# A change to a kernel

A Trainium2 kernel in raw Bass. Each change is traced through the code before it is run; then its result is given, and at the end why.

## The inputs

From the reference program:

~~~python
kernel_name = 'mk_decoder_postln_d1_seqx_r8_6a964c'
~~~

The reference program's inputs, by name, type and shape:

~~~text
x: float32 [4, 256, 256]
fside_BxS2xS2_0: float32 [4, 256, 256]
ctx_1024: float32 [4, 256, 128]
L0_attn_Lambda_unconstrained_re: float32 [32]
L0_attn_Lambda_im: float32 [32]
L0_attn_B_re: float32 [32, 256]
L0_attn_B_im: float32 [32, 256]
L0_attn_C_re: float32 [256, 32]
L0_attn_C_im: float32 [256, 32]
L0_attn_D: float32 [256]
L0_attn_log_Delta: float32 [64]
L0_ffn_gate_up_proj: float32 [8, 352, 256]
L0_ffn_down_proj: float32 [8, 256, 176]
L0_ffn_router_w: float32 [8, 256]
~~~

## The kernel

This version passes the check below. Parts that the changes do not touch are left out, as marked.

~~~python
from contextlib import ExitStack
import math
import concourse.bass as bass
from concourse import mybir
F32 = mybir.dt.float32
F32R = mybir.dt.float32r
BF16 = mybir.dt.bfloat16
I32 = mybir.dt.int32
U32 = mybir.dt.uint32
ALU = mybir.AluOpType
ACT = mybir.ActivationFunctionType
AX = mybir.AxisListType
P = 128
B = 4
S = 256
D = 256
TT = S // P
DC = D // P
# ... lines 19 to 21 left out
E = 8
H = 176
GU = 2 * H
EH = E * H
HC = EH // P
GUW = E + E * GU
SLOTS = TT * E
BANKS = 3
# ... lines 30 to 40 left out
assert EH % P == 0 and TT * E + GU <= 512
def decoder_block(nc, x, xT, wT, dwT, bT, c1, c2, params, d_rows, guT, dpT, out):
    with ExitStack() as ctx:
        def sb(name, shape, dt=F32):
            return ctx.enter_context(nc.sbuf_tensor(name, shape, dt))
        def sem(name):
            return ctx.enter_context(nc.semaphore(name))
        ps_gu = ctx.enter_context(nc.psum_tensor("ps_gu", [P, BANKS, 512], F32))
# ... lines 49 to 53 left out
        u_tok = sb("u_tok", [P, TT, D])
        u_feat = sb("u_feat", [P, DC, S])
        w_feat = sb("w_feat", [P, DC, 2 * I2])
        dw_feat = sb("dw_feat", [P, D])
        bt = sb("bt", [P, DC, P])
        c1_raw, c2_raw = sb("c1_raw", [P, D]), sb("c2_raw", [P, D])
        cw1, cw2 = sb("cw1", [P, D]), sb("cw2", [P, D])
        d_raw, d_plus1 = sb("d_raw", [P, D]), sb("d_plus1", [P, D])
# ... lines 62 to 64 left out
        dp_raw = sb("dp_raw", [P, HC, D])
        dp_hi, dp_lo = sb("dp_hi", [P, HC, D], F32R), sb("dp_lo", [P, HC, D], F32R)
        ident, ones = sb("ident", [P, P]), sb("ones", [P, P])
        times = sb("times", [P, S])
        expert_no = sb("expert_no", [P, E])
# ... lines 70 to 80 left out
        u_res = sb("u_res", [P, TT, D])
        s1, x1 = sb("s1", [P, TT, D]), sb("x1", [P, TT, D])
# ... lines 83 to 88 left out
        xq_r, wq_r = sb("xq_r", [P, TT, D]), sb("wq_r", [P, 2, D])
# ... lines 90 to 95 left out
        as2, dws2 = sb("as2", [P, S]), sb("dws2", [P, D])
        qmax2, qsc2, qinv2 = sb("qmax2", [P, 4]), sb("qsc2", [P, 4]), sb("qinv2", [P, 4])
        aq_r, dq_r = sb("aq_r", [P, TT, I2]), sb("dq_r", [P, DC, I2])
        aq, dq = sb("aq", [P, S], BF16), sb("dq", [P, D], BF16)
        diag2 = sb("diag2", [P, 2, P])
        scale_rows2 = sb("scale_rows2", [P, D])
# ... lines 102 to 113 stand in the diff
        hid_hi, hid_lo = sb("hid_hi", [P, HC, P], F32R), sb("hid_lo", [P, HC, P], F32R)
        s3, y3 = sb("s3", [P, D]), sb("y3", [P, TT, D])
        st3, mv3, rs3 = sb("st3", [P, 6]), sb("mv3", [P, 2]), sb("rs3", [P, 2])
        l_par, l_bt, l_c, l_d, l_gu, l_dp = (sem(n) for n in ("l_par", "l_bt", "l_c", "l_d", "l_gu", "l_dp"))
        l_uf, l_ut, l_w, l_dw = (sem(n) for n in ("l_uf", "l_ut", "l_w", "l_dw"))
        consts_ready, cw_ready, weights_hi, weights_lo = (
            sem(n) for n in ("consts_ready", "cw_ready", "weights_hi", "weights_lo"))
        delta_ready, ln_ready, decay_log_ready, decay_ready, cycles_ready, trig_ready, table_ready = (
            sem(n) for n in ("delta_ready", "ln_ready", "decay_log_ready", "decay_ready", "cycles_ready",
                             "trig_ready", "table_ready"))
        dve_chain, act_chain, pool_chain = sem("dve_chain"), sem("act_chain"), sem("pool_chain")
        guh_ready = sem("guh_ready")
        (p_done, z_ready, zc_ready, zs_ready, y_done, ures_ready, var1_ready, rstd1_ready, x1_ready, x1T_done,
         w_max_done, ratio_ready, smooth_ready, xs_ready, ws_ready, xsT_done, wsT_done, qsc_ready, diag_ready,
         xqr_ready, wqr_ready, xqT_done, wqT_done, xq_ready, wq_ready, h_done, rows_done, rows_ready,
# ... lines 129 to 142 stand in the diff
        moe_done, moe_read, var3_ready, rstd3_ready, y3_ready = (
            sem(n) for n in ("moe_done", "moe_read", "var3_ready", "rstd3_ready", "y3_ready"))
        stored = [sem("stored0"), sem("stored1")]
        NG = len(GROUPS)
        def first(b):
            return isinstance(b, int) and b == 0
# ... lines 149 to 196 left out
        def _(pe):
# ... lines 198 to 201 left out
            def gate_up(b, k):
                t, e = divmod(k, E)
                if k == 0:
                    pe.wait_ge(x2hi_ready, b + 1)
                    pe.wait_ge(x2lo_ready, b + 1)
                    if first(b):
                        pe.wait_ge(weights_hi, 1)
                        pe.wait_ge(weights_lo, 2)
                if k >= BANKS:
                    pe.wait_ge(hid_ready, b * SLOTS + k - BANKS + 1)
                lo = 0 if k == 0 else E
                for c in range(DC):
                    tok, col = slice(t * P, (t + 1) * P), slice(lo + e * GU, E + (e + 1) * GU)
                    last = split_matmul(ps_gu[:, k % BANKS, lo:E + GU], x2_hi[:, c, tok], x2_lo[:, c, tok],
                                        gu_hi[:, c, col], gu_lo[:, c, col], c == 0, c == DC - 1)
                if k == 0:
                    for c in range(DC):
                        tok = slice(P, TT * P)
                        last = split_matmul(ps_gu[:, 0, E + GU:E + GU + E], x2_hi[:, c, tok], x2_lo[:, c, tok],
                                            gu_hi[:, c, 0:E], gu_lo[:, c, 0:E], c == 0, c == DC - 1)
                last.then_inc(gu_done, 1)
            def hid_transpose(b, t, g):
                lo, hi = GROUPS[g]
                pe.wait_ge(hid_ready, b * SLOTS + t * E + EXPERTS_OF_GROUP[g])
# ... lines 226 to 232 left out
            def down(b, t, g):
# ... lines 234 to 237 left out
                for c in range(lo, hi):
                    last = split_matmul(ps_out[:, 0:D], hid_hi[:, c], hid_lo[:, c], dp_hi[:, c], dp_lo[:, c],
# ... lines 240 to 248 left out
            def row_broadcast(dst, dg, done):
                for i in range(2):
                    last = pe.matmul(dst[:, i * P:(i + 1) * P], ones[:], dg[:, i], start=True, stop=True)
                last.then_inc(done, 1)
            def state_in(b):
                pe.wait_ge(l_uf, 16 * (b + 1))
                for c in range(DC):
                    last = pe.matmul(ps_s[:, 0:S], bt[:, c], u_feat[:, c], start=(c == 0), stop=(c == DC - 1))
                last.then_inc(p_done, 1)
            def state_out(b):
                pe.wait_ge(zc_ready, b + 1)
                pe.wait_ge(zs_ready, b + 1)
                for t in range(TT):
                    pe.matmul(ps_s[:, t * D:(t + 1) * D], zc[:, t * P:(t + 1) * P], cw1[:], start=True, stop=False)
                    last = pe.matmul(ps_s[:, t * D:(t + 1) * D], zs[:, t * P:(t + 1) * P], cw2[:],
                                     start=False, stop=True)
                last.then_inc(y_done, 1)
            def x1_transpose(b):
                pe.wait_ge(x1_ready, b + 1)
                transpose_to(ps_s, blocks(x1, TT, DC), x1T_done)
            def smooth_transpose(b):
                pe.wait_ge(xs_ready, b + 1)
                transpose_to(ps_b, blocks(xs, DC, TT), xsT_done)
                pe.wait_ge(ws_ready, b + 1)
                transpose_to(ps_a, blocks(ws, DC, 2), wsT_done)
            def quant_transpose(b):
                pe.wait_ge(xqr_ready, b + 1)
                transpose_to(ps_b, blocks(xq_r, TT, DC), xqT_done)
                pe.wait_ge(wqr_ready, b + 1)
                transpose_to(ps_a, blocks(wq_r, 2, DC), wqT_done)
            def expert_in(b):
# ... lines 280 to 288 left out
            def smooth2_transpose(b):
                pe.wait_ge(as2_ready, b + 1)
                transpose_to(ps_a, [as2[:, t * P:(t + 1) * P] for t in range(TT)], as2T_done)
                transpose_to(ps_b, [dws2[:, c * P:(c + 1) * P] for c in range(DC)], dws2T_done)
            def quant2_transpose(b):
                pe.wait_ge(aqr_ready, b + 1)
                transpose_to(ps_a, [aq_r[:, t] for t in range(TT)], aqT_done)
                pe.wait_ge(dqr_ready, b + 1)
                transpose_to(ps_b, [dq_r[:, c] for c in range(DC)], dqT_done)
            def expert_out(b):
                pe.wait_ge(aq_ready, b + 1)
                pe.wait_ge(dq_ready, b + 1)
                for t in range(TT):
                    last = pe.matmul(ps_a[:, t * D:(t + 1) * D], aq[:, t * P:(t + 1) * P], dq[:],
                                     start=True, stop=True)
                last.then_inc(out2_done, 1)
                pe.wait_ge(diag2_ready, b + 1)
                row_broadcast(ps_b, diag2, rows2_done)
            def x2_transpose(b):
# ... lines 308 to 355 stand in the diff
                    down(m, 1, 1)
# ... lines 357 to 362 stand in the diff
            pe.wait_ge(consts_ready, 1)
            state_in(0)
# ... lines 365 to 370 stand in the diff
            body(B - 2, B - 1, None)
            body(B - 1, None, None)
        @block.scalar
        def _(act):
            steps = [0]
            def then(ins):
                steps[0] += 1
                ins.then_inc(act_chain, 1)
                act.wait_ge(act_chain, steps[0])
            def silu(b, k):
                act.wait_ge(gu_done, b * SLOTS + k + 1)
                act.activation(sil[:, k % BANKS], ps_gu[:, k % BANKS, E:E + H], ACT.Silu).then_inc(sil_ready, 1)
            def hid_hi_copy(b, t, g):
                lo, hi = GROUPS[g]
                act.wait_ge(hidT_done, b * TT * NG + t * NG + g + 1)
                act.activation(hid_hi[:, lo:hi], ps_tr[:, 0:(hi - lo) * P].rearrange("p (c m) -> p c m", m=P),
                               ACT.Copy).then_inc(hid_hi_ready, 1)
            def smooth_x(b):
                act.wait_ge(smooth_ready, b + 1)
                for c in range(DC):
                    last = act.activation(xs[:, c], ps_s[:, c * S:(c + 1) * S], ACT.Copy,
                                          scale=smooth[:, 1, c:c + 1])
                last.then_inc(xs_ready, 1)
            def smooth_w(b):
                for c in range(DC):
                    last = act.activation(ws[:, c], w_feat[:, c], ACT.Copy, scale=smooth[:, 0, c:c + 1])
                last.then_inc(ws_ready, 1)
            def quant_x(b):
                act.wait_ge(qsc_ready, b + 1)
                for t in range(TT):
                    last = act.activation(xq_r[:, t], ps_b[:, t * D:(t + 1) * D], ACT.Identity,
                                          scale=qinv[:, t:t + 1], bias=round_bias[:])
                last.then_inc(xqr_ready, 1)
            def unround(b):
                act.wait_ge(xqT_done, b + 1)
                act.activation(xq[:], ps_b[:].rearrange("p (c s) -> p c s", c=DC), ACT.Identity,
                               bias=unround_bias[:]).then_inc(xq_ready, 1)
                act.wait_ge(wqT_done, b + 1)
                act.activation(wq[:], ps_a[:].rearrange("p (c s) -> p c s", c=DC), ACT.Identity,
                               bias=unround_bias[:]).then_inc(wq_ready, 1)
            def rows_copy(b):
                act.wait_ge(rows_done, b + 1)
                act.activation(scale_rows[:], ps_a[:, 0:S], ACT.Copy).then_inc(rows_ready, 1)
            def expert_silu(b):
                act.wait_ge(gate_ready, b + 1)
                act.activation(sgate[:], gate[:], ACT.Silu).then_inc(sgate_ready, 1)
            def quant_a(b):
                act.wait_ge(qsc2_ready, b + 1)
                for t in range(TT):
                    last = act.activation(aq_r[:, t], ps_a[:, t * I2:(t + 1) * I2], ACT.Identity,
                                          scale=qinv2[:, t:t + 1], bias=round_bias[:])
                last.then_inc(aqr_ready, 1)
            def unround2(b):
                act.wait_ge(aqT_done, b + 1)
                act.activation(aq[:], ps_a[:, 0:S], ACT.Identity, bias=unround_bias[:]).then_inc(aq_ready, 1)
                act.wait_ge(dqT_done, b + 1)
                act.activation(dq[:], ps_b[:, 0:D], ACT.Identity, bias=unround_bias[:]).then_inc(dq_ready, 1)
            def rows2_copy(b):
                act.wait_ge(rows2_done, b + 1)
                act.activation(scale_rows2[:], ps_b[:, 0:D], ACT.Copy).then_inc(rows2_ready, 1)
            def x2_hi_copy(b):
                act.wait_ge(x2T_done, b + 1)
                if not first(b):
                    act.wait_ge(gu_done, b * SLOTS)
                act.activation(x2_hi[:], ps_b[:].rearrange("p (c s) -> p c s", c=DC),
                               ACT.Copy).then_inc(x2hi_ready, 1)
            def gap_tanh(b):
# ... lines 438 to 470 stand in the diff
                if b is not None:
                    x2_hi_copy(b)
                if m is not None:
# ... lines 474 to 482 stand in the diff
            act.activation(sv[:, 2:3], sv[:, 1:2], ACT.Ln, bias=1.0).then_inc(ln_ready, 1)
            act.wait_ge(cycles_ready, 1)
            act.activation(cos_t[:], cyc[:, 5], ACT.Sin, scale=TWO_PI)
            act.activation(sin_t[:], cyc[:, 4], ACT.Sin, scale=TWO_PI).then_inc(trig_ready, 1)
            act.wait_ge(l_gu, 16)
            for c in range(DC):
                act.activation(gu_hi[:, c], gu_raw[:, c], ACT.Copy).then_inc(guh_ready, 1)
            smooth_x(0)
            smooth_w(0)
            act.wait_ge(l_dp, 16)
            act.activation(dp_hi[:], dp_raw[:], ACT.Copy).then_inc(weights_hi, 1)
            quant_x(0)
            unround(0)
            rows_copy(0)
            expert_silu(0)
# ... lines 498 to 507 stand in the diff
            body(B - 1, None, None)
        @block.gpsimd
        def _(pool):
            steps = [0]
            def then(ins):
                steps[0] += 1
                ins.then_inc(pool_chain, 1)
                pool.wait_ge(pool_chain, steps[0])
# ... lines 516 to 518 left out
            def residual(b):
                pool.wait_ge(l_ut, 16 * (b + 1))
                if not first(b):
# ... lines 522 to 528 left out
            def rstd(n, var_ready, mv, rs, ready):
                pool.wait_ge(var_ready, n)
                then(pool.tensor_tensor(rs[:, 0], mv[:, :, 1], ln_eps[:], ALU.add))
                pool.tensor_tensor(rs[:, 1], rs[:, 0], minus_half[:], ALU.pow).then_inc(ready, 1)
            def smoothing(b):
                pool.wait_ge(ratio_ready, b + 1)
                for i in range(2):
                    last = pool.tensor_tensor(smooth[:, i], ratio[:], half_pair[:, i], ALU.pow)
                last.then_inc(smooth_ready, 1)
            def smoothing2(b):
                pool.wait_ge(ratio2_ready, b + 1)
                for i in range(2):
                    last = pool.tensor_tensor(smooth2[:, i:i + 1], ratio2[:], half_pair[:, i, 0:1], ALU.pow)
                last.then_inc(smooth2_ready, 1)
            def diagonals(n, sc_ready, sc, dg, ready):
                pool.wait_ge(sc_ready, n)
# ... lines 545 to 550 stand in the diff
                    pool.wait_ge(moe_read, TT * b)
                pool.tensor_tensor(x2_res[:], x2[:], ones[:, 0:1].broadcast_to([P, TT, D]),
                                   ALU.mult).then_inc(x2res_ready, 1)
            def rstd_out(b, t):
                pool.wait_ge(var3_ready, b * TT + t + 1)
                then(pool.tensor_tensor(rs3[:, 0:1], mv3[:, 1:2], ln_eps[:, 0:1], ALU.add))
                pool.tensor_tensor(rs3[:, 1:2], rs3[:, 0:1], minus_half[:, 0:1], ALU.pow).then_inc(rstd3_ready, 1)
            def body(m, b, s):
# ... lines 559 to 562 left out
                if s is not None:
                    zs_product(s)
                if b is not None:
                    smoothing2(b)
                if s is not None:
# ... lines 568 to 579 stand in the diff
                    keep_x2(b)
            pool.memset(euler[:], EULER)
            pool.memset(minus_half[:], -0.5)
            pool.memset(ln_eps[:], LN_EPS)
            pool.memset(half_pair[:, 0], 0.5)
# ... lines 585 to 587 left out
            then(pool.memset(ones[:], 1.0))
# ... lines 589 to 595 left out
            pool.iota(expert_no[:], [[1, E]], base=0, channel_multiplier=0, allow_small_or_imprecise_dtypes=True)
# ... lines 597 to 605 left out
            then(pool.tensor_scalar(d_plus1[:], d_raw[:], 1.0, 1.0, ALU.mult, ALU.add))
            pool.wait_ge(l_c, 32)
            pool.tensor_scalar(cw1[:], c1_raw[:], signs[:, 0:1], 1.0, ALU.mult, ALU.mult)
            pool.tensor_scalar(cw2[:], c2_raw[:], -2.0, 1.0, ALU.mult, ALU.mult).then_inc(cw_ready, 1)
            residual(0)
            zs_product(0)
            rstd(1, var1_ready, mv1, rs1, rstd1_ready)
# ... lines 613 to 618 stand in the diff
            down_lo(0, 3)
            zs_product(1)
            down_lo(3, 5)
            smoothing2(0)
# ... lines 623 to 631 stand in the diff
                body(b - 1, b, b + 1)
                restart()
            body(B - 2, B - 1, None)
            body(B - 1, None, None)
        @block.vector
        def _(dve):
            steps = [0]
            def then(ins):
                steps[0] += 1
                ins.then_inc(dve_chain, 1)
                dve.wait_ge(dve_chain, steps[0])
# ... lines 643 to 645 left out
            def hidden(b, k):
                t, e = divmod(k, E)
                dve.wait_ge(sil_ready, b * SLOTS + k + 1)
# ... lines 649 to 651 left out
                dve.scalar_tensor_tensor(hid[:, e * H:(e + 1) * H], sil[:, k % BANKS], combine[:, t, e:e + 1],
                                         ps_gu[:, k % BANKS, E + H:E + GU], ALU.mult, ALU.mult).then_inc(hid_ready, 1)
            def hid_lo_sub(b, t, g):
                lo, hi = GROUPS[g]
                dve.wait_ge(hid_hi_ready, b * TT * NG + t * NG + g + 1)
                dve.tensor_tensor(hid_lo[:, lo:hi], ps_tr[:, 0:(hi - lo) * P].rearrange("p (c m) -> p c m", m=P),
                                  hid_hi[:, lo:hi], ALU.subtract).then_inc(hid_lo_ready, 1)
            def moe_sum(b, t):
                dve.wait_ge(moe_done, b * TT + t + 1)
                dve.wait_ge(x2res_ready, b + 1)
                ins = dve.tensor_tensor(s3[:], ps_out[:, 0:D], x2_res[:, t], ALU.add)
# ... lines 663 to 666 left out
            def moe_norm(b, t):
                dve.wait_ge(rstd3_ready, b * TT + t + 1)
                if not first(b):
                    dve.wait_ge(stored[t], 16 * b)
                dve.tensor_scalar(y3[:, t], s3[:], mv3[:, 0:1], rs3[:, 1:2], ALU.subtract,
                                  ALU.mult).then_inc(y3_ready, 1)
            def weight_max(b):
                dve.wait_ge(l_w, 16 * (b + 1))
                dve.tensor_reduce(amax_w[:, 0:DC], w_feat[:], AX.X, ALU.max, apply_absolute_value=True)
            def weight_max2(b):
                dve.wait_ge(l_dw, 16 * (b + 1))
                then(dve.tensor_reduce(amax_w[:, DC:DC + 1], dw_feat[:], AX.X, ALU.max, apply_absolute_value=True))
                then(dve.tensor_scalar(amax_w[:], amax_w[:], Q_EPS, None, ALU.max))
                then(dve.reciprocal(rec_w[:], amax_w[:]))
            def state_scan(b):
                dve.wait_ge(p_done, b + 1)
                then(dve.tensor_tensor(v_in[:], ps_s[:, 0:S], table[:], ALU.mult))
                if not first(b):
                    dve.wait_ge(zs_ready, b)
                dve.tensor_tensor_scan(z[:], sv[:, 7:8].broadcast_to([P, S]), v_in[:], 0.0, ALU.mult,
                                       ALU.add).then_inc(z_ready, 1)
# ... lines 688 to 695 left out
                last.then_inc(ready, 1)
            def state_sum(b):
                dve.wait_ge(y_done, b + 1)
                dve.wait_ge(ures_ready, b + 1)
                then(dve.tensor_tensor(s1[:], ps_s[:].rearrange("p (t d) -> p t d", t=TT), u_res[:], ALU.add))
# ... lines 701 to 706 stand in the diff
                last.then_inc(x1_ready, 1)
            def smooth_ratio(b):
                dve.wait_ge(x1T_done, b + 1)
                then(dve.tensor_reduce(amax_x[:], ps_s[:].rearrange("p (c s) -> p c s", c=DC), AX.X, ALU.max,
                                       apply_absolute_value=True))
                then(dve.scalar_tensor_tensor(ratio[:], amax_x[:], Q_EPS, rec_w[:, 0:DC], ALU.max, ALU.mult))
                dve.tensor_scalar(ratio[:], ratio[:], Q_EPS * Q_EPS, None, ALU.max).then_inc(ratio_ready, 1)
            def quant_scales(b):
# ... lines 715 to 722 left out
            def quant_w(b):
                dve.wait_ge(qsc_ready, b + 1)
                for h in range(2):
                    last = dve.tensor_scalar(wq_r[:, h], ps_a[:, h * D:(h + 1) * D], qinv[:, 2 + h:3 + h], ROUND,
                                             ALU.mult, ALU.add)
                last.then_inc(wqr_ready, 1)
            def gate_up_scale(b):
                dve.wait_ge(h_done, b + 1)
                dve.wait_ge(rows_ready, b + 1)
                dve.scalar_tensor_tensor(gate[:], ps_b[:, 0:S], qsc[:, 2:3], scale_rows[:], ALU.mult,
                                         ALU.mult).then_inc(gate_ready, 1)
                then(dve.scalar_tensor_tensor(up[:], ps_b[:, S:2 * S], qsc[:, 3:4], scale_rows[:], ALU.mult,
                                              ALU.mult))
            def expert_act(b):
                dve.wait_ge(sgate_ready, b + 1)
                then(dve.tensor_tensor(act2[:], sgate[:], up[:], ALU.mult))
                then(dve.tensor_reduce(amax_a[:], act2[:], AX.X, ALU.max, apply_absolute_value=True))
                then(dve.scalar_tensor_tensor(ratio2[:], amax_a[:], Q_EPS, rec_w[:, DC:DC + 1], ALU.max, ALU.mult))
                dve.tensor_scalar(ratio2[:], ratio2[:], Q_EPS * Q_EPS, None, ALU.max).then_inc(ratio2_ready, 1)
            def smooth2_both(b):
                dve.wait_ge(smooth2_ready, b + 1)
                dve.tensor_scalar(as2[:], act2[:], smooth2[:, 1:2], None, ALU.mult)
                dve.tensor_scalar(dws2[:], dw_feat[:], smooth2[:, 0:1], None, ALU.mult).then_inc(as2_ready, 1)
            def quant_scales2(b):
# ... lines 747 to 750 left out
                then(dve.tensor_reduce(qmax2[:, 2:4], ps_b[:, 0:D].rearrange("p (t d) -> p t d", t=2), AX.X,
# ... lines 752 to 755 left out
                for c in range(DC):
                    last = dve.tensor_scalar(dq_r[:, c], ps_b[:, c * I2:(c + 1) * I2], qinv2[:, 2 + c:3 + c],
                                             ROUND, ALU.mult, ALU.add)
                last.then_inc(dqr_ready, 1)
            def expert_sum(b):
                dve.wait_ge(out2_done, b + 1)
                dve.wait_ge(rows2_ready, b + 1)
                for t in range(TT):
# ... lines 764 to 770 stand in the diff
            def x2_norm(b):
                dve.wait_ge(rstd2_ready, b + 1)
                if not first(b):
                    dve.wait_ge(x2res_ready, b)
                for t in range(TT):
                    last = dve.tensor_scalar(x2[:, t], s2[:, t], mv2[:, t, 0:1], rs2[:, 1, t:t + 1],
                                             ALU.subtract, ALU.mult)
                last.then_inc(x2_ready, 1)
            def x2_lo_sub(b):
                dve.wait_ge(x2hi_ready, b + 1)
                dve.tensor_tensor(x2_lo[:], ps_b[:].rearrange("p (c s) -> p c s", c=DC), x2_hi[:],
# ... lines 782 to 852 stand in the diff
                if b is not None:
                    x2_lo_sub(b)
# ... lines 855 to 868 stand in the diff
            def tables():
                x_re, lam_im = par[:, 0:1], par[:, 1:2]
                delta, decay = column(3), column(7)
                dve.wait_ge(delta_ready, 1)
                then(dve.tensor_scalar(column(8), lam_im, delta, 1.0 / (2 * math.pi), ALU.mult, ALU.mult))
                then(dve.tensor_scalar(column(9), column(8), ROUND, ROUND, ALU.add, ALU.subtract))
                then(dve.tensor_tensor(column(10), column(8), column(9), ALU.subtract))
                then(dve.tensor_scalar(column(11), column(10), ROUND13, ROUND13, ALU.add, ALU.subtract))
                then(dve.tensor_tensor(column(12), column(10), column(11), ALU.subtract))
                dve.wait_ge(consts_ready, 1)
                then(dve.tensor_scalar(cyc[:, 0], times[:], column(11), None, ALU.mult))
                then(dve.tensor_scalar(cyc[:, 1], cyc[:, 0], ROUND, ROUND, ALU.add, ALU.subtract))
                then(dve.tensor_tensor(cyc[:, 2], cyc[:, 0], cyc[:, 1], ALU.subtract))
                then(dve.scalar_tensor_tensor(cyc[:, 3], times[:], column(12), cyc[:, 2], ALU.mult, ALU.add))
                dve.tensor_scalar(cyc[:, 0], cyc[:, 3], ROUND, ROUND, ALU.add, ALU.subtract)
                then(dve.tensor_scalar(cyc[:, 1], cyc[:, 3], 0.25, None, ALU.add))
                dve.tensor_tensor(cyc[:, 4], cyc[:, 3], cyc[:, 0], ALU.subtract)
                then(dve.tensor_scalar(cyc[:, 2], cyc[:, 1], ROUND, ROUND, ALU.add, ALU.subtract))
                dve.tensor_tensor(cyc[:, 5], cyc[:, 1], cyc[:, 2], ALU.subtract).then_inc(cycles_ready, 1)
                dve.wait_ge(ln_ready, 1)
                then(dve.tensor_scalar(column(4), x_re, 0.0, column(2), ALU.max, ALU.add))
                then(dve.tensor_scalar(column(5), column(4), SSM_EPS, NEG_BIAS, ALU.add, ALU.add))
                dve.tensor_scalar(column(6), column(5), delta, -1.0, ALU.mult, ALU.mult).then_inc(decay_log_ready, 1)
                then(dve.tensor_tensor(column(13), lam_im, lam_im, ALU.mult))
                then(dve.scalar_tensor_tensor(column(14), column(5), column(5), column(13), ALU.mult, ALU.add))
# ... lines 894 to 901 left out
                dve.tensor_scalar(column(20), column(18), c_1, column(16), ALU.mult, ALU.subtract)
                then(dve.tensor_scalar(column(21), column(19), c_1, column(17), ALU.mult, ALU.subtract))
                dve.scalar_tensor_tensor(column(22), column(19), s_1, column(20), ALU.mult, ALU.add)
                then(dve.scalar_tensor_tensor(column(23), column(18), s_1, column(21), ALU.mult, ALU.subtract))
                dve.tensor_tensor(column(24), column(22), signs[:, 1:2], ALU.mult)
                then(dve.tensor_tensor(column(25), column(22), signs[:, 2:3], ALU.mult))
                dve.scalar_tensor_tensor(column(26), column(23), signs[:, 2:3], column(24), ALU.mult, ALU.add)
                then(dve.scalar_tensor_tensor(column(27), column(23), signs[:, 1:2], column(25), ALU.mult,
                                              ALU.subtract))
                then(dve.tensor_scalar(table_t[:], cos_t[:], column(26), None, ALU.mult))
                then(dve.scalar_tensor_tensor(table[:], sin_t[:], column(27), table_t[:], ALU.mult, ALU.add))
            def gate_up_lo(i):
# ... lines 914 to 916 left out
                return dve.tensor_tensor(gu_lo[:, c, cols], gu_raw[:, c, cols], gu_hi[:, c, cols], ALU.subtract)
            tables()
            weight_max(0)
            weight_max2(0)
            state_scan(0)
            gate_up_lo(0)
            state_sum(0)
            x1_norm(0)
            smooth_ratio(0)
            gate_up_lo(1)
            quant_scales(0)
            quant_w(0)
            weight_max(1)
            state_scan(1)
# ... lines 931 to 949 stand in the diff
                restart()
            body(B - 2, B - 1, None)
            body(B - 1, None, None)
def kernel(x, fside_BxS2xS2_0, ctx_1024, L0_attn_Lambda_unconstrained_re, L0_attn_Lambda_im, L0_attn_B_re,
# ... lines 954 to 963 left out
    gate_up = np.asarray(L0_ffn_gate_up_proj).reshape(E * GU, D)
    arrays = {
# ... lines 966 to 974 left out
        "guT": np.concatenate([np.asarray(L0_ffn_router_w), gate_up], axis=0).T,
        "dpT": np.asarray(L0_ffn_down_proj).transpose(0, 2, 1).reshape(EH, D),
# ... lines 977 to 983 left out
    args["out"] = nc.dram_tensor("out", (B, S, D), F32, kind="ExternalOutput").ap()
# ... lines 985 to 987 left out
~~~

## The check

Each version is built for the chip and then run in the instruction-level simulator with its race detector on. The run must end, and the outputs must be finite and agree with the reference within bounds. A version can fail by a data race, a semaphore race, a deadlock, NaN or inf, wrong values, a read of memory that it has not written, or a refusal by the build. The simulator fills memory that was never written with NaN and refuses most reads of bytes that still belong to an earlier tile.

## Change 1, to the kernel above

~~~diff
--- before.py
+++ after.py
@@ -102,12 +102,12 @@
         y2, s2, x2 = sb("y2", [P, TT, D]), sb("s2", [P, TT, D]), sb("x2", [P, TT, D])
         st2, mv2, rs2 = sb("st2", [P, TT, 6]), sb("mv2", [P, TT, 2]), sb("rs2", [P, 2, TT])
         x2_hi, x2_lo = sb("x2_hi", [P, DC, S], F32R), sb("x2_lo", [P, DC, S], F32R)
-        x2_res = sb("x2_res", [P, TT, D])
-        logits, top = sb("logits", [P, TT, E]), sb("top", [P, TT, 8])
+        x1_res, x2_res = sb("x1_res", [P, TT, D]), sb("x2_res", [P, TT, D])
+        top = sb("top", [P, TT, 8])
         top_at, top_no = sb("top_at", [P, TT, 8], U32), sb("top_no", [P, TT, 2])
         gap, half_tanh = sb("gap", [P, TT]), sb("half_tanh", [P, TT])
-        share = sb("share", [P, 2, TT])
-        one_hot = sb("one_hot", [P, TT, E])
+        one_hot = sb("one_hot", [P, 2, TT, E])
+        both, apart = sb("both", [P, TT, E]), sb("apart", [P, TT, E])
         combine = sb("combine", [P, TT, E])
         sil = sb("sil", [P, BANKS, H])
         hid = sb("hid", [P, EH])
@@ -129,14 +129,14 @@
          gate_ready, sgate_ready, ratio2_ready, smooth2_ready, as2_ready, as2T_done, dws2T_done, qsc2_ready,
          diag2_ready, aqr_ready, dqr_ready, aqT_done, dqT_done, aq_ready, dq_ready, out2_done, rows2_done,
          rows2_ready, var2_ready, rstd2_ready, x2_ready, x2T_done, x2hi_ready, x2lo_ready, x2res_ready,
-         sum2_ready, gap_ready, tanh_ready) = (sem(n) for n in (
+         sum2_ready, x1res_ready, gap_ready, tanh_ready) = (sem(n) for n in (
              "p_done z_ready zc_ready zs_ready y_done ures_ready var1_ready rstd1_ready x1_ready x1T_done "
              "w_max_done ratio_ready smooth_ready xs_ready ws_ready xsT_done wsT_done qsc_ready diag_ready "
              "xqr_ready wqr_ready xqT_done wqT_done xq_ready wq_ready h_done rows_done rows_ready "
              "gate_ready sgate_ready ratio2_ready smooth2_ready as2_ready as2T_done dws2T_done qsc2_ready "
              "diag2_ready aqr_ready dqr_ready aqT_done dqT_done aq_ready dq_ready out2_done rows2_done "
              "rows2_ready var2_ready rstd2_ready x2_ready x2T_done x2hi_ready x2lo_ready x2res_ready "
-             "sum2_ready gap_ready tanh_ready").split())
+             "sum2_ready x1res_ready gap_ready tanh_ready").split())
         gu_done, sil_ready, hid_ready = sem("gu_done"), sem("sil_ready"), sem("hid_ready")
         hidT_done, hid_hi_ready, hid_lo_ready = (
             sem(n) for n in ("hidT_done", "hid_hi_ready", "hid_lo_ready"))
@@ -308,48 +308,39 @@
                 pe.wait_ge(x2_ready, b + 1)
                 transpose_to(ps_b, blocks(x2, TT, DC), x2T_done)
             def body(m, b, s):
-                for k in range(SLOTS):
+                for k in range(1, SLOTS):
                     if m is not None:
-                        if k > 0:
-                            gate_up(m, k)
-                        if k == 4:
-                            hid_transpose(m, 0, 0)
-                        if k == 7:
-                            hid_transpose(m, 0, 1)
-                        if k == 8:
-                            down(m, 0, 0)
-                        if k == 9:
-                            hid_transpose(m, 0, 2)
-                        if k == 10:
-                            down(m, 0, 1)
-                        if k == 12:
-                            down(m, 0, 2)
-                        if k == 15:
-                            down(m, 1, 0)
-                            hid_transpose(m, 1, 1)
-                    if b is not None:
-                        if k == 1:
-                            smooth_transpose(b)
-                        if k == 4:
-                            quant_transpose(b)
-                        if k == 5:
-                            expert_in(b)
-                        if k == 9:
-                            smooth2_transpose(b)
-                        if k == 11:
-                            quant2_transpose(b)
+                        gate_up(m, k)
+                    if s is not None and k == 1:
+                        state_in(s)
+                    if b is not None and k == 2:
+                        quant_transpose(b)
+                    if b is not None and k == 4:
+                        expert_in(b)
+                    if m is not None and k == 4:
+                        hid_transpose(m, 0, 0)
+                    if s is not None and k == 5:
+                        state_out(s)
+                    if m is not None and k == 7:
+                        hid_transpose(m, 0, 1)
+                        down(m, 0, 0)
+                    if b is not None and k == 8:
+                        smooth2_transpose(b)
+                    if m is not None and k == 9:
+                        hid_transpose(m, 0, 2)
+                        down(m, 0, 1)
+                    if b is not None and k == 10:
+                        quant2_transpose(b)
                     if m is not None and k == 11:
                         hid_transpose(m, 1, 0)
-                    if b is not None:
-                        if k == 12:
-                            expert_out(b)
-                        if k == 15 and s is not None:
-                            x1_transpose(s)
-                    if s is not None:
-                        if k == 2:
-                            state_in(s)
-                        if k == 6:
-                            state_out(s)
+                        down(m, 0, 2)
+                    if b is not None and k == 11:
+                        expert_out(b)
+                    if s is not None and k == 12:
+                        x1_transpose(s)
+                    if m is not None and k == 15:
+                        down(m, 1, 0)
+                        hid_transpose(m, 1, 1)
                 if b is not None:
                     x2_transpose(b)
                 if m is not None:
@@ -357,6 +348,8 @@
                     hid_transpose(m, 1, 2)
                 if b is not None:
                     gate_up(b, 0)
+                if s is not None:
+                    smooth_transpose(s)
                 if m is not None:
                     down(m, 1, 2)
             pe.wait_ge(l_bt, 16)
@@ -365,6 +358,7 @@
             pe.wait_ge(cw_ready, 1)
             state_out(0)
             x1_transpose(0)
+            smooth_transpose(0)
             body(None, 0, 1)
             with pe.Fori(1, B - 1) as b:
                 body(b - 1, b, b + 1)
@@ -438,33 +432,35 @@
                 act.wait_ge(gap_ready, b + 1)
                 act.activation(half_tanh[:], gap[:], ACT.Tanh, scale=0.5).then_inc(tanh_ready, 1)
             def body(m, b, s):
-                for k in range(SLOTS):
+                for k in range(1, SLOTS):
                     if m is not None:
-                        if k > 0:
-                            silu(m, k - 1)
-                        if k == 5:
-                            hid_hi_copy(m, 0, 0)
-                        if k == 8:
-                            hid_hi_copy(m, 0, 1)
-                        if k == 10:
-                            hid_hi_copy(m, 0, 2)
-                    if b is not None:
-                        if k == 3:
-                            quant_x(b)
-                        if k == 5:
-                            unround(b)
-                        if k == 6:
-                            rows_copy(b)
-                        if k == 7:
-                            expert_silu(b)
-                        if k == 11:
-                            quant_a(b)
-                        if k == 12:
-                            unround2(b)
+                        silu(m, k - 1)
+                    if b is not None and k == 1:
+                        quant_x(b)
+                    if b is not None and k == 3:
+                        unround(b)
+                    if m is not None and k == 5:
+                        hid_hi_copy(m, 0, 0)
+                    if b is not None and k == 5:
+                        rows_copy(b)
+                    if b is not None and k == 6:
+                        expert_silu(b)
+                    if m is not None and k == 8:
+                        hid_hi_copy(m, 0, 1)
+                    if b is not None and k == 9:
+                        quant_a(b)
+                    if m is not None and k == 10:
+                        hid_hi_copy(m, 0, 2)
+                    if b is not None and k == 11:
+                        unround2(b)
                     if m is not None and k == 12:
                         hid_hi_copy(m, 1, 0)
-                    if b is not None and k == 13:
+                    if b is not None and k == 12:
                         rows2_copy(b)
+                    if s is not None and k == 14:
+                        smooth_x(s)
+                    if s is not None and k == 15:
+                        smooth_w(s)
                 if m is not None:
                     silu(m, SLOTS - 1)
                     hid_hi_copy(m, 1, 1)
@@ -474,9 +470,6 @@
                     hid_hi_copy(m, 1, 2)
                 if b is not None:
                     gap_tanh(b)
-                if s is not None:
-                    smooth_x(s)
-                    smooth_w(s)
             act.wait_ge(l_par, 16)
             then(act.activation(sv[:, 0:1], par[:, 0:1], ACT.Abs))
             then(act.activation(sv[:, 1:2], sv[:, 0:1], ACT.Exp, scale=-1.0))
@@ -498,10 +491,10 @@
             quant_a(0)
             unround2(0)
             rows2_copy(0)
+            smooth_x(1)
+            smooth_w(1)
             x2_hi_copy(0)
             gap_tanh(0)
-            smooth_x(1)
-            smooth_w(1)
             with act.Fori(1, B - 1) as b:
                 body(b - 1, b, b + 1)
             body(B - 2, B - 1, None)
@@ -545,6 +538,12 @@
                 for i in range(2):
                     last = pool.tensor_tensor(dg[:, i], ident[:], sc[:, i:i + 1].broadcast_to([P, P]), ALU.mult)
                 last.then_inc(ready, 1)
+            def keep_x1(b):
+                pool.wait_ge(x1_ready, b + 1)
+                if not first(b):
+                    pool.wait_ge(sum2_ready, b)
+                pool.tensor_tensor(x1_res[:], x1[:], ones[:, 0:1].broadcast_to([P, TT, D]),
+                                   ALU.mult).then_inc(x1res_ready, 1)
             def keep_x2(b):
                 pool.wait_ge(x2_ready, b + 1)
                 if not first(b):
@@ -568,12 +567,14 @@
                     rstd(s + 1, var1_ready, mv1, rs1, rstd1_ready)
                 if b is not None:
                     diagonals(b + 1, qsc2_ready, qsc2[:, 2:4], diag2, diag2_ready)
+                if s is not None:
+                    smoothing(s)
                 if m is not None:
                     rstd_out(m, 0)
                 if b is not None:
                     rstd(b + 1, var2_ready, mv2, rs2, rstd2_ready)
                 if s is not None:
-                    smoothing(s)
+                    keep_x1(s)
                 if m is not None:
                     rstd_out(m, 1)
                 if b is not None:
@@ -613,6 +614,7 @@
             def down_lo(lo, hi):
                 return pool.tensor_tensor(dp_lo[:, lo:hi], dp_raw[:, lo:hi], dp_hi[:, lo:hi], ALU.subtract)
             smoothing(0)
+            keep_x1(0)
             residual(1)
             diagonals(1, qsc_ready, qsc[:, 0:2], diag, diag_ready)
             pool.wait_ge(weights_hi, 1)
@@ -623,9 +625,10 @@
             rstd(2, var1_ready, mv1, rs1, rstd1_ready)
             diagonals(1, qsc2_ready, qsc2[:, 2:4], diag2, diag2_ready)
             down_lo(5, 8)
+            smoothing(1)
             rstd(1, var2_ready, mv2, rs2, rstd2_ready)
             down_lo(8, HC).then_inc(weights_lo, 1)
-            smoothing(1)
+            keep_x1(1)
             keep_x2(0)
             restart()
             with pool.Fori(1, B - 1) as b:
@@ -701,6 +704,8 @@
                 statistics(s1, st1, mv1, var1_ready)
             def x1_norm(b):
                 dve.wait_ge(rstd1_ready, b + 1)
+                if not first(b):
+                    dve.wait_ge(x1res_ready, b)
                 for t in range(TT):
                     last = dve.tensor_scalar(x1[:, t], s1[:, t], mv1[:, t, 0:1], rs1[:, 1, t:t + 1],
                                              ALU.subtract, ALU.mult)
@@ -764,7 +769,8 @@
                     last = dve.scalar_tensor_tensor(y2[:, t], ps_a[:, t * D:(t + 1) * D], qsc2[:, t:t + 1],
                                                     scale_rows2[:], ALU.mult, ALU.mult)
                 then(last)
-                dve.tensor_tensor(s2[:], y2[:], x1[:], ALU.add).then_inc(sum2_ready, 1)
+                dve.wait_ge(x1res_ready, b + 1)
+                dve.tensor_tensor(s2[:], y2[:], x1_res[:], ALU.add).then_inc(sum2_ready, 1)
             def expert_statistics(b):
                 dve.wait_ge(sum2_ready, b + 1)
                 statistics(s2, st2, mv2, var2_ready)
@@ -782,71 +788,70 @@
                                   ALU.subtract).then_inc(x2lo_ready, 1)
             def route_top(b):
                 dve.wait_ge(gu_done, b * SLOTS + 1)
-                dve.tensor_copy(logits[:, 0], ps_gu[:, 0, 0:E])
-                then(dve.tensor_copy(logits[:, 1], ps_gu[:, 0, E + GU:E + GU + E]))
-                for t in range(TT):
-                    last = dve.max(top[:, t], logits[:, t])
+                logits = [ps_gu[:, 0, 0:E], ps_gu[:, 0, E + GU:E + GU + E]]
+                for t in range(TT):
+                    last = dve.max(top[:, t], logits[t])
                 then(last)
                 dve.tensor_tensor(gap[:], top[:, :, 0], top[:, :, 1], ALU.subtract).then_inc(gap_ready, 1)
                 for t in range(TT):
-                    last = dve.max_index(top_at[:, t], top[:, t], logits[:, t])
+                    last = dve.max_index(top_at[:, t], top[:, t], logits[t])
                 then(last)
                 then(dve.tensor_copy(top_no[:], top_at[:, :, 0:2]))
+                for i in range(2):
+                    for t in range(TT):
+                        last = dve.tensor_scalar(one_hot[:, i, t], expert_no[:], top_no[:, t, i:i + 1], 0.5,
+                                                 ALU.is_equal, ALU.mult)
+                then(last)
+                dve.tensor_tensor(both[:], one_hot[:, 0], one_hot[:, 1], ALU.add)
+                then(dve.tensor_tensor(apart[:], one_hot[:, 0], one_hot[:, 1], ALU.subtract))
             def route_shares(b):
                 dve.wait_ge(tanh_ready, b + 1)
-                dve.tensor_scalar(share[:, 0], half_tanh[:], 0.5, 0.5, ALU.mult, ALU.add)
-                then(dve.tensor_scalar(share[:, 1], half_tanh[:], -0.5, 0.5, ALU.mult, ALU.add))
-                for t in range(TT):
-                    dve.tensor_scalar(combine[:, t], expert_no[:], top_no[:, t, 0:1], share[:, 0, t:t + 1],
-                                      ALU.is_equal, ALU.mult)
-                    last = dve.tensor_scalar(one_hot[:, t], expert_no[:], top_no[:, t, 1:2],
-                                             share[:, 1, t:t + 1], ALU.is_equal, ALU.mult)
+                for t in range(TT):
+                    last = dve.scalar_tensor_tensor(combine[:, t], apart[:, t], half_tanh[:, t:t + 1], both[:, t],
+                                                    ALU.mult, ALU.add)
                 then(last)
-                then(dve.tensor_tensor(combine[:], combine[:], one_hot[:], ALU.add))
             def body(m, b, s):
-                for k in range(SLOTS):
+                for k in range(1, SLOTS):
                     if m is not None:
-                        if k > 0:
-                            hidden(m, k - 1)
-                        if k == 5:
-                            hid_lo_sub(m, 0, 0)
-                        if k == 8:
-                            hid_lo_sub(m, 0, 1)
-                        if k == 10:
-                            hid_lo_sub(m, 0, 2)
-                        if k == 13:
-                            hid_lo_sub(m, 1, 0)
-                            moe_sum(m, 0)
-                    if b is not None:
-                        if k == 2:
-                            quant_scales(b)
-                        if k == 3:
-                            quant_w(b)
-                        if k == 6:
-                            gate_up_scale(b)
-                        if k == 7:
-                            expert_act(b)
-                        if k == 8:
-                            smooth2_both(b)
-                        if k == 10:
-                            quant_scales2(b)
-                        if k == 13:
-                            expert_sum(b)
-                        if k == 14:
-                            expert_statistics(b)
-                    if s is not None:
-                        if k == 4:
-                            state_scan(s)
-                        if k == 5:
-                            weight_max(s)
-                        if k == 8:
-                            state_sum(s)
-                        if k == 12:
-                            weight_max2(s)
-                        if k == 14:
-                            x1_norm(s)
+                        hidden(m, k - 1)
+                    if b is not None and k == 1:
+                        quant_w(b)
+                    if s is not None and k == 3:
+                        state_scan(s)
+                    if s is not None and k == 4:
+                        weight_max(s)
+                    if m is not None and k == 5:
+                        hid_lo_sub(m, 0, 0)
+                    if b is not None and k == 5:
+                        gate_up_scale(b)
+                    if b is not None and k == 6:
+                        expert_act(b)
+                    if b is not None and k == 7:
+                        smooth2_both(b)
+                    if s is not None and k == 7:
+                        state_sum(s)
+                    if m is not None and k == 8:
+                        hid_lo_sub(m, 0, 1)
+                    if b is not None and k == 9:
+                        quant_scales2(b)
+                    if m is not None and k == 10:
+                        hid_lo_sub(m, 0, 2)
+                    if s is not None and k == 10:
+                        x1_norm(s)
+                    if s is not None and k == 11:
+                        weight_max2(s)
+                    if m is not None and k == 12:
+                        hid_lo_sub(m, 1, 0)
+                    if b is not None and k == 12:
+                        expert_sum(b)
+                    if b is not None and k == 13:
+                        expert_statistics(b)
+                    if s is not None and k == 13:
+                        smooth_ratio(s)
                     if b is not None and k == 14:
                         x2_norm(b)
+                    if m is not None and k == 14:
+                        moe_sum(m, 0)
                 if m is not None:
                     hid_lo_sub(m, 1, 1)
                     hidden(m, SLOTS - 1)
@@ -855,14 +860,14 @@
                 if m is not None:
                     moe_norm(m, 0)
                     hid_lo_sub(m, 1, 2)
-                if s is not None:
-                    smooth_ratio(s)
                 if b is not None:
                     route_top(b)
-                if b is not None:
                     route_shares(b)
                 if m is not None:
                     moe_sum(m, 1)
+                if s is not None:
+                    quant_scales(s)
+                if m is not None:
                     moe_norm(m, 1)
             def column(i):
                 return sv[:, i:i + 1]
@@ -931,19 +936,20 @@
             gate_up_scale(0)
             expert_act(0)
             smooth2_both(0)
+            quant_scales2(0)
             state_sum(1)
-            quant_scales2(0)
             gate_up_lo(2)
             weight_max2(1)
+            x1_norm(1)
             expert_sum(0)
             expert_statistics(0)
-            x1_norm(1)
+            smooth_ratio(1)
             x2_norm(0)
             gate_up_lo(3).then_inc(weights_lo, 1)
             x2_lo_sub(0)
-            smooth_ratio(1)
             route_top(0)
             route_shares(0)
+            quant_scales(1)
             restart()
             with dve.Fori(1, B - 1) as b:
                 body(b - 1, b, b + 1)
~~~

### Trace

1. The diff, in its order.
 - Allocations: `x1_res` [P,TT,D] is new. `logits` and `share` are gone, `one_hot` grows to [P,2,TT,E], and `both` and `apart` are new. Growth is about 2 KiB per partition.
 - Semaphores: `x1res_ready` is added to both lists at the same position.
 - PE body: k runs from 1, stages are renumbered, and `smooth_transpose(s)` moves to the tail after `gate_up(b, 0)`. The prologue gains `smooth_transpose(0)`.
 - ACT body: stages are renumbered, `smooth_x`/`smooth_w(s)` move to k=14/15, and the prologue order changes.
 - Pool: `keep_x1` is new, `smoothing(s)` moves before `rstd_out(m, 0)`, `keep_x1(s)` takes its old place, and the prologue changes.
 - DVE: `x1_norm` waits on `x1res_ready`, `expert_sum` reads `x1_res`, `route_top` reads PSUM directly, and `combine` has new arithmetic. Stages are renumbered, with `moe_sum(m, 0)` moved from k=13 to the end of k=14 and `quant_scales(s)` moved to the tail.

2. The x1 copy. `keep_x1(b)` waits `x1_ready >= b+1` and, after the first, `sum2_ready >= b`, then increments `x1res_ready`. `expert_sum(b)` waits `x1res_ready >= b+1` before reading `x1_res`. `x1_norm(b)` waits `x1res_ready >= b` before overwriting `x1`. For b=0, `keep_x1(0)` follows `smoothing(0)`. For b=1, `keep_x1(1)` waits `sum2_ready >= 1`, given by `expert_sum(0)`, and DVE's `x1_norm(1)` waits only for value 1. PE also reads `x1`, but `x1_transpose(0)` precedes `smooth_ratio(0)` through `x1T_done`. Writer and readers are covered.

3. The smoothing transposes at the tail. They write ps_b and ps_a. ps_b was last read by `x2_hi_copy(b)` and `x2_lo_sub(b)`, and `gate_up(b, 0)`, earlier on PE, waits `x2hi_ready` and `x2lo_ready` at b+1. ps_a was last read by `expert_sum(b)`, which precedes `x2_norm(b)` on DVE, and `x2_transpose(b)` waits `x2_ready`. `xs` comes from ACT at k=14, guarded by `smooth_ready` after DVE k=13 and Pool. `state_in(s)` at k=1 of the next body rewrites ps_s after PE has waited `xs_ready`. Both banks are protected.

4. Combine weights. `one_hot` holds 0.5 at the chosen expert. `both` is the sum and `apart` the difference, so combine is 0.5(1+tanh) for the first expert and 0.5(1-tanh) for the second. That equals the old shares. `both` and `apart` are complete before `route_shares` reads them: `both` is issued before the `apart` instruction that `then` waits for, and a wait on `tanh_ready` follows. The values agree.

5. Logits in PSUM. `max` and `max_index` take one PSUM tensor with `top` in SBUF, which the PSUM rules allow. Bank 0 is not rewritten until `gate_up(b, 3)` waits `hid_ready >= b*16+1`, after `hidden(b, 0)`, which is later on DVE. Is another engine in bank 0 meanwhile? `gap_ready` is incremented before `max_index` reads `logits[t]`. ACT's `gap_tanh(b)` waits only for `gap_ready`, and its next work is `silu(b, 0)`, which waits `gu_done >= b*16+1`, already met, and reads `ps_gu[:, 0, E:E+H]`. So an ACT read and a DVE read of bank 0 are unordered. The Trainium skill's PSUM page counts read against read on one bank and quadrant as a collision when they overlap. The tanh runs between them on ACT while the two 8-element searches run on DVE, so the overlap depends on timing. The old code had copied the logits to SBUF before `gap_ready`. This is a possible fault.

6. DVE against Pool at the late stages of the loop's first trip, b=1, m=0, s=2. DVE at k=13 does `expert_statistics(1)`, taking `var2_ready` to 2, then `smooth_ratio(2)`. At k=14, after `hidden(0, 13)`, the order is `x2_norm(b)` and then `moe_sum(m, 0)`. `x2_norm(1)` begins with `dve.wait_ge(rstd2_ready, b + 1)`, a wait for 2. The prologue's `rstd(1, var2_ready, ...)` gave only 1.

7. Who gives the second increment? On Pool, `rstd(b + 1, var2_ready, mv2, rs2, rstd2_ready)` in the body. The printed order there is `diagonals`, `smoothing(s)`, `rstd_out(m, 0)`, then that `rstd`. `rstd_out(0, 0)` starts with `pool.wait_ge(var3_ready, b * TT + t + 1)`, a wait for 1.

8. Who raises `var3_ready`? The end of `moe_sum` (lines 663-666) is left out. The value `rstd_out` reads is `mv3`, statistics of `s3`, and `s3` is written by `moe_sum`. `moe_norm` is printed in full: it waits `rstd3_ready` and only raises `y3_ready`. The other statistics calls name `var1_ready` and `var2_ready`. No `moe_sum` runs in the prologue (its end, lines 931 to 949, is shown by the diff) nor in DVE stages 1 to 13 of this trip. So `var3_ready` cannot reach 1 before `moe_sum(0, 0)` is issued.

9. Closing the ring: DVE stands in `x2_norm(1)` awaiting `rstd2_ready` 2. Pool stands in `rstd_out(0, 0)` awaiting `var3_ready` 1. Its raiser, `moe_sum(0, 0)`, is behind `x2_norm(1)` on DVE. Could an earlier Pool item release it? `smoothing(2)` finishes from `ratio_ready` at k=13, so Pool does arrive at `rstd_out`; nothing before it supplies `rstd2_ready`. Formerly `moe_sum(m, 0)` ran at k=13, ahead of `x2_norm` at k=14, and the same Pool order went through. The cycle holds on every schedule.

10. Remaining PE order. `hid_transpose(m, 1, 0)` at k=11 stands ahead of `down(m, 0, 2)`; the group 0 hid_hi buffer it feeds was used by `down(m, 0, 0)` at k=7, earlier in PE order. `down(m, 0, 2)` needs the group 2 subtraction from DVE k=10. `moe_done` is therefore available, and only DVE's own order holds `moe_sum(m, 0)` back.

11. Weighing. The bank 0 read pair in step 5 depends on timing and is only reads. The DVE-Pool cycle is certain in the first trip having both m and b. The forecast is that the run stops at b=1, with DVE on `rstd2_ready` and Pool on `var3_ready`.

Verdict before the run: it deadlocks (chance of passing: 3 in 100).

### Result

The version failed with a data race.

~~~text
PsumBankConflict: PSUM bank conflict (core 0): Activation READ(ps_gu) and the earlier DVE READ(ps_gu) both use PSUM bank 0, partitions 0-31, and nothing orders them: the earlier instruction is DVE instruction #107 and engine Activation is only synchronized with DVE instructions through #105.
Prior Instruction I-1739 : DVE MaxIndex out=[dt.uint32@top_at_set+8:[[16, 128], [1, 8]]] in=[dt.float32@top_set+8:[[16, 128], [1, 8]], dt.float32@ps_gu_set+360:[[1536, 128], [1, 8]]]  update:S[dve_chain]++1
Current Instruction I-1106 : ACT Activation wait:S[gu_done]>=R[Activation_tmp_1103] out=[dt.float32@sil_set:[[528, 128], [1, 176]]] in=[dt.float32@ps_gu_set+8:[[1536, 128], [1, 176]], 0, 1, 0] func=ActivationFunctionType.Silu  update:S[sil_ready]++1
~~~

## Trying a fix

Step 5 found it: ACT's Silu I-1106 is ordered only through DVE #105, while MaxIndex I-1739, #107, reads the same bank 0. `gap_ready` must follow both searches. Steps 6 to 9 name a second fault, `x2_norm(b)` ahead of `moe_sum(m, 0)`; that order needs reversing.

~~~diff
--- before.py
+++ after.py
@@ -793,8 +793,8 @@
                     last = dve.max(top[:, t], logits[t])
                 then(last)
-                dve.tensor_tensor(gap[:], top[:, :, 0], top[:, :, 1], ALU.subtract).then_inc(gap_ready, 1)
                 for t in range(TT):
                     last = dve.max_index(top_at[:, t], top[:, t], logits[t])
                 then(last)
+                dve.tensor_tensor(gap[:], top[:, :, 0], top[:, :, 1], ALU.subtract).then_inc(gap_ready, 1)
                 then(dve.tensor_copy(top_no[:], top_at[:, :, 0:2]))
                 for i in range(2):
@@ -849,8 +849,8 @@
                     if s is not None and k == 13:
                         smooth_ratio(s)
+                    if m is not None and k == 14:
+                        moe_sum(m, 0)
                     if b is not None and k == 14:
                         x2_norm(b)
-                    if m is not None and k == 14:
-                        moe_sum(m, 0)
                 if m is not None:
                     hid_lo_sub(m, 1, 1)
~~~

The gap subtraction now starts after the wait on both searches, so `gap_tanh` and the next `silu` follow them. In the loop `moe_sum(m, 0)` releases `rstd_out(m, 0)`, after which Pool can serve `x2_norm(b)`. Its input comes from `down(m, 0, 2)` at k=11, so no new ring appears. Chain counts and space are unchanged. The left-out waits and the renumbered stages never reached by the failed run remain the risk. Chance of passing: 84 in 100.

The patched version passed the check.

The pass confirms that the two edits together clear the reported conflict and that the loop runs to its end; neither was tested alone, and the patched version was not run on a chip. The first edit removes the reported conflict, and the second breaks the ring that steps 6 to 9 infer. The patch gives up the overlap of `gap_tanh(b)` with the two index searches, and `x2_norm(b)` now stands behind `moe_sum(m, 0)`. PSUM logits and the other stage moves stay.

## Why change 1 failed

The deciding rule is the message's: two engines that use one PSUM bank in the same quadrant of 32 partitions need an order between them, and two reads are enough. Before the change both searches read an SBUF copy of the logits made ahead of `gap_ready`.

For the second fault, a wait cannot stand on an engine ahead of that engine's own work on which the awaited increment depends; DVE's old order, `moe_sum(m, 0)` before `x2_norm(b)`, kept that.

The Trainium skill's PSUM page says that a ScalarE read overlapping a VectorE read on one bank and quadrant raises `PSUM_COLLISION` and mostly returns wrong data, so on a chip the results are at risk whenever the two overlap.

The trace in hindsight. Step 5 found the exact pair, but called it "a possible fault" whose "overlap depends on timing", and step 11 discounted it as "only reads". The checker asks for an ordering, not a measured overlap. Step 5 had itself cited the page that counts read against read.

Step 11 also left out which fault is met first. The unordered Silu is ACT's k=1 work in the first loop trip. The cycle of steps 6 to 9 closes only at DVE's k=14, after `hidden(m, 13)`, which itself needs the Silus of slots 0 to 13.

The waits of the cycle stand in the printed order, but that `moe_sum` raises `var3_ready` is inferred, because lines 663 to 666 are left out. No run shows the cycle, because the failing run stopped earlier and the patched version mends both faults at once: DVE there issues `moe_sum(m, 0)` before `x2_norm(b)`.

To carry over. When a change makes instructions read PSUM in place of an SBUF copy, check that the semaphore releasing another engine into that bank and quadrant is raised after the last such read, reads against reads included. When two faults are found, rank them by where in the loop trip each is met.
